# A change to a kernel

A Trainium2 kernel in raw Bass. Each change is traced through the code before it is run; then its result is given, and at the end why.

## The kernel

This version passes the check below. Parts that the changes do not touch are left out, as marked.

~~~python
from contextlib import ExitStack
import numpy as np
import concourse.bass as bass
import concourse.mybir as mybir
from concourse.alu_op_type import AluOpType as ALU
F32 = mybir.dt.float32
BF16 = mybir.dt.bfloat16
I8 = mybir.dt.int8
I32 = mybir.dt.int32
ACT = mybir.ActivationFunctionType
AX_X = mybir.AxisListType.X
P = 128
BATCH, SEQ, EMBED = 8, 1024, 256
HEADS, KV_HEADS, HEAD_DIM = 16, 8, 16
GROUP = HEADS // KV_HEADS
TOKENS = BATCH * SEQ
TILES = TOKENS // P
UNITS = BATCH * KV_HEADS
BLOCKS = SEQ // P
HALF = SEQ // 2
EC = EMBED // P
PARTS = 3
QK_CHUNKS = 3
STRIP = 32
STRIPS = P // STRIP
PAIRS = ((3, 0, 0, 0, 1), (2, 1, 0, 0, 1), (1, 2, 0, 0, 0))
SPLIT_ROWS = sum(p[0] for p in PAIRS) * HEAD_DIM
ALIBI_ROWS = 3 * BLOCKS
ROW_K = SPLIT_ROWS + ALIBI_ROWS
# ... lines 30 to 32 left out
MAXIMA = MAX_ROWS * GROUP * BLOCKS
LN_EPS = 1e-5
Q_EPS = 1e-6
Q_MAX = 127.0
ROUND = 12582912.0
SCALE = HEAD_DIM ** -0.5
PREP_AHEAD = 11
X_AHEAD = PREP_AHEAD + 3
NORMED = 3
TOKEN = 4
MEAN, VAR, RSTD, XINV = range(TOKEN)
SCALES = 4
OUT_BEHIND = 9
BANKS = 3
RING = 32
TURN = 32
QUARTER = SEQ // 4
# ... lines 50 to 55 stand in the diff
        made=0 < u and u - 1 + PREP_AHEAD < TILES,
        normed=u + 1 + PREP_AHEAD < TILES,
        stats=u + 2 + PREP_AHEAD < TILES,
        prev=u > 0,
        proj=u >= OUT_BEHIND,
        next_x=u + X_AHEAD < TILES,
        next_att=u + 1 >= OUT_BEHIND,
        row_heads=max(0, min(GROUP, UNITS - 1 - u)),
        row_set=u + 3 < UNITS,
        last=u == UNITS - 1,
    )
# ... lines 67 to 81 left out
SET_LOADS = (1 + GROUP) * len(PAIRS) + 1
WHOLE_SET = SET_LOADS + 1
# ... lines 84 to 97 left out
def build(nc, x, x_t, wqk_t, wv_t, wo_t, w8_t, w_scale, bias_attn, bias_lin, q_alibi, k_alibi, diag,
          eye, parts_dram, token_dram, att_dram, out):
    ctx = ExitStack()
    with ctx:
        def sb(name, shape, dt=F32):
            return ctx.enter_context(nc.sbuf_tensor(name, shape, dt))
        def sem(name):
            return ctx.enter_context(nc.semaphore(name))
        wqk = sb("wqk", [P, EC, QK_CHUNKS * P])
        wv = sb("wv", [P, EC, P])
        wo = sb("wo", [P, EC, EMBED])
        w8_words = sb("w8_words", [P, EC, EMBED // 4], I32)
        w8 = sb("w8", [P, EC, EMBED], BF16)
        wscale = sb("wscale", [P, EMBED])
        bias = sb("bias", [P, EMBED])
        bias2 = sb("bias2", [P, EMBED])
        eye_f = sb("eye_f", [P, P])
        eye_b = sb("eye_b", [P, P], BF16)
# ... lines 116 to 121 stand in the diff
        xn = sb("xn", [P, NORMED, EMBED])
        amax = sb("amax", [P, 2, 1])
        xscale = sb("xscale", [P, SCALES, 1])
        xt = sb("xt", [P, SCALES, EC, P])
        xt_step = sb("xt_step", [P, 2, EC, P])
        xround = sb("xround", [P, EMBED])
        xq = sb("xq", [P, 2, EMBED], BF16)
        xn_t = sb("xn_t", [P, 2, EC, P])
        xq_t = sb("xq_t", [P, 2, EC, P], BF16)
        rest = sb("rest", [P, 2, QK_CHUNKS * P])
        parts = sb("parts", [P, 2, PARTS, QK_CHUNKS * P], BF16)
        qk = sb("qk", [P, 2, QK_CHUNKS * P])
        lin = sb("lin", [P, 2, EMBED])
        proj = sb("proj", [P, 2, EMBED])
        v_all = sb("v_all", [P, RING, P])
        k_set = sb("k_set", [P, SETS, SEQ], BF16)
        q_set = sb("q_set", [P, SETS, GROUP, SEQ], BF16)
# ... lines 139 to 143 left out
        neg_max_t = sb("neg_max_t", [MAXIMA, P], BF16)
        probs = sb("probs", [P, PBUFS, GROUP, SEQ])
# ... lines 146 to 149 left out
        att_t = sb("att_t", [P, 2, EC, P])
        att_last = sb("att_last", [P, EC, SEQ])
        out_tile = sb("out_tile", [P, 2, EMBED])
        ps_row = [ctx.enter_context(nc.psum_tensor(f"ps_row{i}", [P, SEQ], F32)) for i in range(2)]
# ... lines 154 to 166 stand in the diff
            banks = [ps_row[i][:, h * HALF:(h + 1) * HALF] for i in range(2) for h in range(2)]
# ... lines 168 to 179 stand in the diff
        token_loaded = [sem(f"token_loaded{i}") for i in range(2)]
# ... lines 181 to 183 left out
        stats_ready = sem("stats_ready")
        rstd_ready = sem("rstd_ready")
        xn_ready = sem("xn_ready")
        xscale_ready = sem("xscale_ready")
        xq_ready = sem("xq_ready")
# ... lines 189 to 194 stand in the diff
        middle_ready = sem("middle_ready")
        low_ready = sem("low_ready")
        parts_stored = [sem(f"parts_stored{i}") for i in range(2)]
        xq_turned = sem("xq_turned")
        xq_t_ready = sem("xq_t_ready")
        lin_made = sem("lin_made")
        lin_scaled = sem("lin_scaled")
        base_ready = sem("base_ready")
        set_loaded = [sem(f"set_loaded{i}") for i in range(SETS)]
# ... lines 204 to 207 left out
        max_turned = sem("max_turned")
        max_t_ready = sem("max_t_ready")
# ... lines 210 to 221 left out
        att_last_loaded = [sem(f"att_last_loaded{i}") for i in range(EC)]
        lin_weighted = sem("lin_weighted")
        projected = sem("projected")
# ... lines 225 to 231 stand in the diff
                eng.wait_ge(s, value)
        def wait_filled(eng, *item):
            eng.wait_ge(ring_filled, PLACE[item] + 1)
        def wait_freed(eng, *item):
# ... lines 236 to 255 stand in the diff
            def load_x(t):
                sp.dma_start(base[:, t % RING, :],
# ... lines 258 to 273 stand in the diff
                        src = parts_dram[bass.ds(row, HEAD_DIM), part:part + (n if step else 1),
# ... lines 275 to 290 stand in the diff
                else:
                    wait_freed(sp, u - 1, "maxima")
                sp.dma_start(q_set[ROW_K:COL_K, slot, :, :].rearrange(
# ... lines 294 to 303 left out
            def load_att_t(t, par):
                wait(sp, att_stored, 16 * GROUP * (t // BLOCKS + 1) * BLOCKS)
                if t >= 2:
# ... lines 307 to 326 stand in the diff
            sp.dma_start(near_bias[:, :, :], diag.rearrange("g p n -> p g n")).then_inc(
                near_loaded, 16)
            def load_xt(t):
                if t >= PREP_AHEAD + SCALES:
                    sp.wait_ge(xt_shifted, t - SCALES - PREP_AHEAD + 1)
# ... lines 332 to 342 stand in the diff
                    sp.wait_ge(xt_scaled, t - 2 - PREP_AHEAD + 1)
                sp.dma_start(token_b[:, t % 2, :, :].rearrange("p n j -> p (n j)"),
                             token_dram[t:t + 1, :, :].rearrange("a n j -> a (n j)").broadcast_to(
                                 [P, TOKEN * P])).then_inc(token_loaded[t % 2], 16)
# ... lines 347 to 358 stand in the diff
            load_token(PREP_AHEAD)
            place_max(0, 0)
            def unit(u, f):
# ... lines 362 to 367 left out
                if f["normed"]:
# ... lines 369 to 374 stand in the diff
                    tiles = min(u + PREP_AHEAD, TILES)
                    wait_parts(tiles, tiles % 2)
                    if u > 0:
                        wait_filled(sp, u - 1, BLOCKS - 1, GROUP - 1, 1)
# ... lines 379 to 386 stand in the diff
                wait(sp, out_ready, t + 1)
# ... lines 388 to 404 left out
        def _(pool):
            pool.memset(half_pow[:, :], -0.5).then_inc(consts_made, 1)
            pool.memset(v_unit[:, :, :, HEAD_DIM + 1:V_COLS], 0.0).then_inc(consts_made, 1)
            pool.memset(v_unit[:, :, :, HEAD_DIM:HEAD_DIM + 1], 1.0).then_inc(consts_made, 1)
            pool.wait_ge(consts_made, 3)
# ... lines 410 to 453 stand in the diff
                wait_freed(pool, u, c, GROUP - 1, 1)
                here = probs[:, c % PBUFS, :, c * P:(c + 1) * P]
                pool.tensor_tensor(here, here, near[:, u % KV_HEADS, :].rearrange(
                    "p (e n) -> p e n", e=GROUP), ALU.mult).then_inc(weighted, 1)
# ... lines 458 to 490 left out
            def keep_rounded(t):
# ... lines 492 to 495 left out
                pool.tensor_scalar(xq_t[:, t % 2, :, :].rearrange("p c n -> p (c n)"),
                                   xround[:, :], -ROUND, -Q_MAX - 1, ALU.add,
# ... lines 498 to 504 stand in the diff
                                   ALU.subtract).then_inc(rest_ready, 1)
            def split_middle(t):
                pool.wait_ge(rest_ready, t + 1)
                pool.tensor_copy(parts[:, t % 2, 1, :], rest[:, t % 2, :]).then_inc(
                    middle_ready, 1)
                find_low(t, t % 2)
            def weigh_linear(t):
                wait_lin_kept(pool, t)
# ... lines 513 to 522 stand in the diff
            def unit(u, f):
                t = u + PREP_AHEAD
                for c in range(BLOCKS):
# ... lines 526 to 540 left out
                    if c == 5 and not f["last"]:
                        pool.wait_ge(v_kept, ((u + 1) // KV_HEADS + 1) * BLOCKS)
                        gather_v(u + 1, (u + 1) % 2)
                    if c == 6 and f["stats"]:
# ... lines 545 to 550 stand in the diff
        @block.vector
        def _(dve):
            def x_at(t):
                return base[:, t % RING, :]
            def find_stats(t, par):
                wait(dve, rstd_ready, 2 * (t - 1))
                dve.bn_stats(stats[:, par, :], x_at(t)).then_inc(stats_ready, 1)
# ... lines 558 to 631 stand in the diff
                    wait(dve, max_split, 2 * (u - 1))
                dve.tensor_reduce(row_max[:, par, e, qb:qb + 1], ps_row[qb % 2][:, :], AX_X,
# ... lines 634 to 700 left out
            turn_pv(UNITS - 1)
# ... lines 702 to 708 stand in the diff
                                  ALU.add).then_inc(last_ready, 1)
        @block.scalar
# ... lines 711 to 754 stand in the diff
                wait_filled(act, u, c, e, h)
                act.activation(probs[:, c % PBUFS, e, h * HALF:(h + 1) * HALF],
                               ring_bank(u, c, e, h), ACT.Exp, scale=SCALE).then_inc(ring_freed, 1)
            def keep_qkv_whole(u):
# ... lines 759 to 763 left out
                act.activation(qk[:, t % 2, :], bank[:, 0:QK_CHUNKS * P], ACT.Copy).then_inc(
                    ring_freed, 1)
            def keep_outputs(u, f):
                bank = ring_bank(u, "outputs")
# ... lines 768 to 774 stand in the diff
                if f["proj"]:
                    done = u - OUT_BEHIND
                    wait(act, out_ready, done - 1)
                    act.activation(proj[:, done % 2, :], bank[:, EMBED:2 * EMBED],
# ... lines 779 to 784 left out
            def unit(u, f):
                for c in range(BLOCKS):
# ... lines 787 to 791 left out
                    if c == 1:
                        if f["made"] or f["proj"]:
# ... lines 794 to 851 stand in the diff
                    mm = pe.matmul(to[at, :], weights[:, at], moving, start=start, stop=stop)
                return mm
            def row_block(u, slot, e, qb):
                wait(pe, row_max_found, BLOCKS * (GROUP * u + e) + qb - 1)
                q = q_set[0:ROW_K, slot, e, qb * P:(qb + 1) * P]
                for h in range(2):
                    here = ps_row[qb % 2][:, h * HALF:(h + 1) * HALF]
                    mm = in_strips(here, q, k_set[0:ROW_K, slot, h * HALF:(h + 1) * HALF], True,
                                   True)
                mm.then_inc(row_scores, 1)
            def turn_max(u, bank):
                pe.wait_ge(max_split, 2 * (u + 1))
                return pe.transpose(max_turn(bank), neg_max[:, :, :].rearrange("p m a -> p (m a)"),
# ... lines 865 to 883 stand in the diff
            def col_half(u, c, e, h):
                bank, slot = take_bank(u, c, e, h), u % SETS
                in_strips(bank, k_set[0:COL_K, slot, c * P:(c + 1) * P],
# ... lines 887 to 977 left out
def kernel(**inputs):
# ... lines 979 to 1002 left out
    parts_dram = nc.dram_tensor("parts_dram", (P, PARTS, QK_CHUNKS * TOKENS), BF16).ap()
    token_dram = nc.dram_tensor("token_dram", (TILES, P, TOKEN), F32).ap()
    att_dram = nc.dram_tensor("att_dram", (EMBED, TOKENS), F32).ap()
# ... lines 1006 to 1009 left out
~~~

## The check

Each version is built for the chip and then run in the instruction-level simulator with its race detector on. The run must end, and the outputs must be finite and agree with the reference within bounds. A version can fail by a data race, a semaphore race, a deadlock, NaN or inf, wrong values, a read of memory that it has not written, or a refusal by the build. The simulator fills memory that was never written with NaN and refuses most reads of bytes that still belong to an earlier tile.

## Change 1, to the kernel above

~~~diff
--- before.py
+++ after.py
@@ -50,6 +50,9 @@
 PBUFS = 4
 SETS = 4
 SLOTS = 2 * BLOCKS
+FIRST_PARTS = 4
+FIRST_X = (0, 1, 4, 8, X_AHEAD)
+FIRST_ROWS = 2 * len(PAIRS) + 1
 def flags_of(u):
     return dict(
         turned=u + PREP_AHEAD < TILES,
@@ -116,6 +119,10 @@
         half_pow = sb("half_pow", [P, 1])
         base = sb("base", [P, RING, EMBED])
         stats = sb("stats", [P, 2, 6])
+        token_first = sb("token_first", [P, PREP_AHEAD, TOKEN])
+        amax_first = sb("amax_first", [P, PREP_AHEAD])
+        xscale_first = sb("xscale_first", [P, PREP_AHEAD])
+        lin_first = sb("lin_first", [P, PREP_AHEAD, EMBED])
         token = sb("token", [P, SCALES, TOKEN])
         token_b = sb("token_b", [P, 2, P, TOKEN])
         var = sb("var", [P, 2])
@@ -154,13 +161,28 @@
         ps_ring = [ctx.enter_context(nc.psum_tensor(f"ps_ring{i}", [P, HALF], F32))
                    for i in range(BANKS)]
         ps_pv = ctx.enter_context(nc.psum_tensor("ps_pv", [P, HALF], F32))
+        spare = probs[:, :, :, :].rearrange("p b e n -> p (b e n)")
+        xn_first = spare[:, 0:PREP_AHEAD * EMBED].rearrange("p (t n) -> p t n", n=EMBED)
+        xn_t_first = spare[:, PREP_AHEAD * EMBED:2 * PREP_AHEAD * EMBED].rearrange(
+            "p (t c n) -> p t c n", c=EC, n=P)
+        parts_more = spare[:, 2 * PREP_AHEAD * EMBED:2 * PREP_AHEAD * EMBED + PARTS * QK_CHUNKS * P]
+        parts_more = parts_more.bitcast(BF16).rearrange("p (b m n) -> p b m n", b=2, m=PARTS)
+        def token_of(t):
+            return token_first[:, t, :] if t < PREP_AHEAD else token[:, t % SCALES, :]
+        def xn_of(t):
+            return xn_first[:, t, :] if t < PREP_AHEAD else xn[:, t % NORMED, :]
+        def parts_of(t):
+            if t < PREP_AHEAD and t % FIRST_PARTS >= 2:
+                return parts_more[:, t % 2, :, :]
+            return parts[:, t % 2, :, :]
         early = [(ps_row[i][:, 0:HALF], ps_row[i][:, HALF:SEQ]) for i in range(2)]
         def ring_bank(*item):
             return ps_ring[PLACE[item] % BANKS][:, :]
         def max_turn(bank):
             return bank.bitcast(BF16)[0:MAXIMA, 0:P]
-        def xq_turn(bank):
-            return bank.bitcast(BF16)[:, 2 * EMBED:3 * EMBED]
+        first_v = ps_ring[0][:, 0:P]
+        first_turned = ps_ring[1][:, :].bitcast(BF16)[:, 0:EMBED]
+        first_lin = ps_pv[:, 0:EMBED]
         def turned_blocks():
             return pv_turned[:, :].rearrange("p (i k c) -> p i k c", i=2, c=TURN)
         def last_bank(t):
@@ -168,12 +190,21 @@
             banks += [ps_ring[0], ps_ring[1], ps_pv, ps_ring[2]]
             return banks[t % BLOCKS][:, 0:EMBED]
         eye_loaded = sem("eye_loaded")
-        qkv_weights_loaded = sem("qkv_weights_loaded")
+        wv_loaded = sem("wv_loaded")
         consts_loaded = sem("consts_loaded")
         alibi_loaded = sem("alibi_loaded")
         consts_made = sem("consts_made")
         w8_ready = sem("w8_ready")
-        first_x_loaded = [sem(f"first_x_loaded{i}") for i in range(2)]
+        first_x_loaded = [sem(f"first_x_loaded{i}") for i in range(len(FIRST_X) - 1)]
+        wqk_loaded = sem("wqk_loaded")
+        w8_loaded = sem("w8_loaded")
+        first_rows_loaded = sem("first_rows_loaded")
+        first_parts_stored = [sem(f"first_parts_stored{i}") for i in range(FIRST_PARTS)]
+        first_amax_ready = sem("first_amax_ready")
+        first_scale_ready = sem("first_scale_ready")
+        first_lin_ready = sem("first_lin_ready")
+        first_lin_weighted = sem("first_lin_weighted")
+        first_base_ready = sem("first_base_ready")
         x_loaded = sem("x_loaded")
         xt_loaded = [sem(f"xt_loaded{i}") for i in range(2)]
         token_stored = sem("token_stored")
@@ -189,6 +220,7 @@
         xn_turned = sem("xn_turned")
         xn_t_ready = sem("xn_t_ready")
         qkv_made = sem("qkv_made")
+        v_made = sem("v_made")
         v_kept = sem("v_kept")
         high_ready = sem("high_ready")
         rest_ready = sem("rest_ready")
@@ -225,7 +257,7 @@
         out_ready = sem("out_ready")
         last_ready = sem("last_ready")
         out_stored = [sem(f"out_stored{i}") for i in range(2)]
-        CONSTS = 16 * 5
+        CONSTS = 16 * 4
         ALIBI = 16
         def wait(eng, s, value):
             if value > 0:
@@ -236,20 +268,23 @@
             eng.wait_ge(ring_freed, PLACE[item] + 1)
         def wait_lin_kept(eng, t):
             u = t - PREP_AHEAD + 1
-            if t < PREP_AHEAD:
-                wait(eng, lin_scaled, t + 1)
-            elif flags_of(u)["proj"]:
-                eng.wait_ge(lin_scaled, PREP_AHEAD + u - OUT_BEHIND + 1)
+            if flags_of(u)["proj"]:
+                eng.wait_ge(lin_scaled, u - OUT_BEHIND + 1)
             else:
                 wait_freed(eng, u, "outputs")
         def run_units(unit):
             for u in range(UNITS):
                 unit(u, flags_of(u))
         def set_count(u, slot, loads):
-            return 16 * (WHOLE_SET * ((u - slot) // SETS) + loads)
-        def staggered(step):
-            for k in range(PREP_AHEAD + 1):
-                step(k if k < PREP_AHEAD else None, k - 1 if k else None, k % 2)
+            return 16 * (WHOLE_SET * ((u - slot) // SETS) + loads - (0 if slot else FIRST_ROWS))
+        def wait_stored(eng, t):
+            if t < PREP_AHEAD:
+                wait(eng, first_parts_stored[t % FIRST_PARTS], 16 * (t // FIRST_PARTS))
+            elif t < PREP_AHEAD + 2:
+                i = t % 2
+                eng.wait_ge(first_parts_stored[i], 16 * len(range(i, PREP_AHEAD, FIRST_PARTS)))
+            else:
+                eng.wait_ge(parts_stored[t % 2], 16 * ((t - PREP_AHEAD) // 2))
         block = ctx.enter_context(nc.Block())
         @block.sync
         def _(sp):
@@ -258,16 +293,20 @@
                              x[bass.ds(t * P, P), :]).then_inc(x_loaded, 16)
             def store_parts(t, par):
                 wait(sp, low_ready, t + 1)
+                stored = (first_parts_stored[t % FIRST_PARTS] if t < PREP_AHEAD
+                          else parts_stored[t % 2])
                 sp.dma_start(parts_dram.rearrange("p m (c t) -> p (m c) t", c=QK_CHUNKS)[
                     :, :, bass.ds(t * P, P)],
-                    parts[:, par, :, :].rearrange("p m (c n) -> p (m c) n", n=P)).then_inc(
-                        parts_stored[par], 16)
+                    parts_of(t).rearrange("p m (c n) -> p (m c) n", n=P)).then_inc(stored, 16)
             def wait_parts(tiles, par):
-                wait(sp, parts_stored[0], 16 * ((tiles + par) // 2))
-                wait(sp, parts_stored[1], 16 * ((tiles - par) // 2))
+                for i in range(FIRST_PARTS):
+                    wait(sp, first_parts_stored[i],
+                         16 * len(range(i, min(tiles, PREP_AHEAD), FIRST_PARTS)))
+                for t in (PREP_AHEAD, PREP_AHEAD + 1):
+                    wait(sp, parts_stored[t % 2], 16 * len(range(t, tiles, 2)))
             def load_set(u, slot):
                 g, tok = u % KV_HEADS, (u // KV_HEADS) * SEQ
-                def rows(dst, chunk, row, pick):
+                def rows(dst, chunk, row, pick, loaded=set_loaded[slot]):
                     at = 0
                     for n, q_part, q_step, k_part, k_step in PAIRS:
                         part, step = (q_part, q_step) if pick == "q" else (k_part, k_step)
@@ -275,16 +314,21 @@
                                          bass.ds(chunk * TOKENS + tok, SEQ)]
                         if not step:
                             src = src.broadcast_to([HEAD_DIM, n, SEQ])
-                        sp.dma_start(dst[at:at + n * HEAD_DIM, :], src).then_inc(
-                            set_loaded[slot], 16)
+                        sp.dma_start(dst[at:at + n * HEAD_DIM, :], src).then_inc(loaded, 16)
                         at += n * HEAD_DIM
                 pairs = KV_HEADS // (QK_CHUNKS - 1)
-                rows(k_set[:, slot, :], QK_CHUNKS - 1, g * HEAD_DIM, "k")
+                rows(k_set[:, slot, :], QK_CHUNKS - 1, g * HEAD_DIM, "k",
+                     first_rows_loaded if u == 0 else set_loaded[slot])
                 for e in range(GROUP):
-                    rows(q_set[:, slot, e, :], g // pairs, (g % pairs * GROUP + e) * HEAD_DIM, "q")
+                    rows(q_set[:, slot, e, :], g // pairs, (g % pairs * GROUP + e) * HEAD_DIM, "q",
+                         first_rows_loaded if u == 0 and e == 0 else set_loaded[slot])
+                if u >= SETS - 1:
+                    load_alibi(u, slot)
+            def load_alibi(u, slot):
+                g = u % KV_HEADS
                 sp.dma_start(k_set[SPLIT_ROWS:COL_K, slot, :],
                              k_alibi[bass.ds(g, 1), :, :].rearrange("a r s -> (a r) s")).then_inc(
-                                 set_loaded[slot], 16)
+                                 first_rows_loaded if u == 0 else set_loaded[slot], 16)
             def place_max(u, slot):
                 if u == 0:
                     sp.wait_ge(max_t_ready, 1)
@@ -307,20 +351,23 @@
                     wait_filled(sp, t - 2 + OUT_BEHIND, "outputs")
                 sp.dma_start(att_t[:, par, :, :], att_dram[:, bass.ds(t * P, P)].rearrange(
                     "(c p) n -> p c n", p=P)).then_inc(att_t_loaded[par], 16)
-            sp.dma_start(base[:, 0, :], x[0:P, :]).then_inc(first_x_loaded[0], 16)
+            def load_first_x(i):
+                a, b = FIRST_X[i:i + 2]
+                sp.dma_start(base[:, a:b, :],
+                             x[a * P:b * P, :].rearrange("(t p) d -> p t d", p=P)).then_inc(
+                                 first_x_loaded[i], 16)
+            load_first_x(0)
             sp.dma_start(eye_f[:, :], eye).then_inc(eye_loaded, 16)
-            for dst, src in ((wqk, wqk_t), (wv, wv_t)):
-                sp.dma_start(dst[:, :, :], src.rearrange("(c p) n -> p c n", p=P)).then_inc(
-                    qkv_weights_loaded, 16)
-            sp.dma_start(base[:, 1:X_AHEAD, :],
-                         x[P:X_AHEAD * P, :].rearrange("(t p) d -> p t d", p=P)).then_inc(
-                             first_x_loaded[1], 16)
-            for dst, src in ((w8_words, w8_t), (wo, wo_t)):
-                sp.dma_start(dst[:, :, :], src.rearrange("(c p) n -> p c n", p=P)).then_inc(
-                    consts_loaded, 16)
-            for dst, src in ((wscale, w_scale), (bias, bias_attn), (bias2, bias_lin)):
-                sp.dma_start(dst[:, :], src.unsqueeze(0).broadcast_to([P, EMBED])).then_inc(
-                    consts_loaded, 16)
+            load_first_x(1)
+            sp.dma_start(wqk[:, :, :], wqk_t.rearrange("(c p) n -> p c n", p=P)).then_inc(
+                wqk_loaded, 16)
+            load_first_x(2)
+            load_first_x(3)
+            sp.dma_start(w8_words[:, :, :], w8_t.rearrange("(c p) n -> p c n", p=P)).then_inc(
+                w8_loaded, 16)
+            sp.dma_start(wv[:, :, :], wv_t.rearrange("(c p) n -> p c n", p=P)).then_inc(wv_loaded, 16)
+            for u in range(SETS - 1):
+                load_alibi(u, u)
             sp.dma_start(q_set[SPLIT_ROWS:ROW_K, :, :, :].rearrange("r s e n -> r s (e n)"),
                          q_alibi.rearrange("r e n -> r (e n)").unsqueeze(1).broadcast_to(
                              [ALIBI_ROWS, SETS, GROUP * SEQ])).then_inc(alibi_loaded, 16)
@@ -332,11 +379,11 @@
                 sp.dma_start(xt[:, t % SCALES, :, :], x_t[:, t * P:(t + 1) * P].rearrange(
                     "(c p) n -> p c n", p=P)).then_inc(xt_loaded[t % 2], 16)
             def store_token(t):
-                sp.wait_ge(xscale_ready, 3 * (t + 1))
+                sp.wait_ge(xscale_ready, 3 * (t - PREP_AHEAD + 1))
                 if t >= PREP_AHEAD + 1:
                     sp.wait_ge(token_stored, 16 * (t - PREP_AHEAD))
                 sp.dma_start(token_dram[t, :, :],
-                             token[:, t % SCALES, :]).then_inc(token_stored, 16)
+                             token_of(t)).then_inc(token_stored, 16)
             def load_token(t):
                 sp.wait_ge(token_stored, 16 * (t - PREP_AHEAD + 1))
                 if t >= PREP_AHEAD + 2:
@@ -347,12 +394,22 @@
             def next_x(t):
                 wait(sp, x_loaded, 16 * (t - X_AHEAD))
                 load_x(t)
-            for t in range(BLOCKS):
+            for t in range(3):
+                store_parts(t, t % 2)
+            for dst, src in ((wscale, w_scale), (bias, bias_attn), (bias2, bias_lin)):
+                sp.dma_start(dst[:, :], src.unsqueeze(0).broadcast_to([P, EMBED])).then_inc(
+                    consts_loaded, 16)
+            store_parts(3, 1)
+            sp.dma_start(wo[:, :, :], wo_t.rearrange("(c p) n -> p c n", p=P)).then_inc(
+                consts_loaded, 16)
+            for t in range(4, BLOCKS):
                 store_parts(t, t % 2)
             wait_parts(BLOCKS, 0)
-            for u in range(3):
+            load_set(0, 0)
+            for t in range(BLOCKS, PREP_AHEAD):
+                store_parts(t, t % 2)
+            for u in range(1, SETS - 1):
                 load_set(u, u)
-                store_parts(BLOCKS + u, (BLOCKS + u) % 2)
             for t in (PREP_AHEAD, PREP_AHEAD + 1):
                 load_xt(t)
             store_token(PREP_AHEAD)
@@ -369,6 +426,8 @@
                     store_token(u + 1 + PREP_AHEAD)
                 if f["made"]:
                     store_parts(u - 1 + PREP_AHEAD, (u - 1 + PREP_AHEAD) % 2)
+                if f["next_att"]:
+                    load_att_t(u + 1 - OUT_BEHIND, (u + 1 - OUT_BEHIND) % 2)
                 if not f["last"]:
                     place_max(u + 1, (u + 1) % SETS)
                 if f["row_set"]:
@@ -379,8 +438,6 @@
                     load_set(u + 3, (u + 3) % SETS)
                 if f["normed"]:
                     load_token(u + 1 + PREP_AHEAD)
-                if f["next_att"]:
-                    load_att_t(u + 1 - OUT_BEHIND, (u + 1 - OUT_BEHIND) % 2)
                 if f["proj"]:
                     store_out(u - OUT_BEHIND, (u - OUT_BEHIND) % 2)
             def store_out(t, par):
@@ -410,44 +467,58 @@
             def find_rstd(t, par):
                 wait(pool, stats_ready, 2 * (t + 1))
                 wait(pool, xn_ready, t - 1)
-                pool.tensor_scalar(var[:, par:par + 1], token[:, t % SCALES, VAR:VAR + 1], LN_EPS,
+                pool.tensor_scalar(var[:, par:par + 1], token_of(t)[:, VAR:VAR + 1], LN_EPS,
                                    1.0, ALU.add, ALU.mult).then_inc(rstd_ready, 1)
                 wait(pool, rstd_ready, 2 * t + 1)
-                pool.tensor_tensor(token[:, t % SCALES, RSTD:RSTD + 1], var[:, par:par + 1],
+                pool.tensor_tensor(token_of(t)[:, RSTD:RSTD + 1], var[:, par:par + 1],
                                    half_pow[:, :], ALU.pow).then_inc(rstd_ready, 1)
             def find_low(t, par):
                 wait(pool, middle_ready, t + 1)
-                pool.tensor_tensor(parts[:, par, 2, :], rest[:, par, :], parts[:, par, 1, :],
+                pool.tensor_tensor(parts_of(t)[:, 2, :], rest[:, par, :], parts_of(t)[:, 1, :],
                                    ALU.subtract).then_inc(low_ready, 1)
-            def add_linear(t, par):
+            def add_linear(t, linear, ready, count):
                 here = base[:, t % RING, :]
-                wait_lin_kept(pool, t)
-                pool.tensor_tensor(here, here, bias[:, :], ALU.add).then_inc(base_ready, 1)
-                wait(pool, base_ready, 2 * t + 1)
-                pool.tensor_tensor(here, here, lin[:, par, :], ALU.add).then_inc(base_ready, 1)
+                pool.tensor_tensor(here, here, bias[:, :], ALU.add).then_inc(ready, 1)
+                wait(pool, ready, 2 * count + 1)
+                pool.tensor_tensor(here, here, linear, ALU.add).then_inc(ready, 1)
+            def add_first_linear(t):
+                here = lin_first[:, t, :]
+                pool.wait_ge(first_lin_ready, t + 1)
+                pool.tensor_tensor(here, here, wscale[:, :], ALU.mult).then_inc(
+                    first_lin_weighted, 1)
+                pool.wait_ge(first_lin_weighted, t + 1)
+                add_linear(t, here, first_base_ready, t)
+            def quantise(t):
+                pool.wait_ge(first_scale_ready, 2 if t < BLOCKS else 4)
+                wait(pool, xq_ready, 2 * t)
+                pool.tensor_scalar(xround[:, :], xn_of(t), token_of(t)[:, XINV:XINV + 1], ROUND,
+                                   ALU.mult, ALU.add).then_inc(xq_ready, 1)
+                pool.wait_ge(xq_ready, 2 * t + 1)
+                wait(pool, xq_turned, t - 1)
+                pool.tensor_scalar(xq[:, t % 2, :], xround[:, :], -ROUND, Q_MAX, ALU.add,
+                                   ALU.min).then_inc(xq_ready, 1)
             def gather_v(u, par):
                 wait(pool, pv_done, BLOCKS * (u - 1))
                 src = v_all[:, bass.ds((u // KV_HEADS) % (RING // BLOCKS) * BLOCKS, BLOCKS),
                             bass.ds(u % KV_HEADS * HEAD_DIM, HEAD_DIM)]
                 pool.tensor_copy(v_unit[:, par, :, 0:HEAD_DIM], src).then_inc(v_unit_ready, 1)
-            find_rstd(0, 0)
-            def first_step(new, old, par):
-                if new is not None and not new == PREP_AHEAD - 1:
-                    find_rstd(new + 1, 1 - par)
-                if old is None:
-                    pool.wait_ge(consts_loaded, CONSTS)
-                    pool.tensor_tensor(bias[:, :], bias[:, :], bias2[:, :], ALU.add).then_inc(
-                        consts_made, 1)
-                    pool.wait_ge(consts_made, 4)
-                else:
-                    find_low(old, 1 - par)
-                    add_linear(old, 1 - par)
-            staggered(first_step)
+            for t in range(3):
+                find_rstd(t, t % 2)
+            for t in range(PREP_AHEAD):
+                if t + 3 < PREP_AHEAD:
+                    find_rstd(t + 3, (t + 3) % 2)
+                find_low(t, t % 2)
             for t in (PREP_AHEAD, PREP_AHEAD + 1):
                 find_rstd(t, t % 2)
+            for t in range(PREP_AHEAD):
+                quantise(t)
+            pool.wait_ge(consts_loaded, CONSTS)
+            pool.tensor_tensor(bias[:, :], bias[:, :], bias2[:, :], ALU.add).then_inc(
+                consts_made, 1)
+            pool.wait_ge(consts_made, 4)
+            pool.wait_ge(v_kept, BLOCKS)
             gather_v(0, 0)
             pool.wait_ge(near_ready, 1)
-            pool.wait_ge(xq_ready, 2 * PREP_AHEAD)
             pool.wait_ge(qkv_made, PREP_AHEAD)
             pool.wait_ge(lin_made, PREP_AHEAD)
             def weigh_near(u, c):
@@ -498,7 +569,7 @@
                                    ALU.max).then_inc(xq_t_ready, 1)
             def split_high(t):
                 wait_freed(pool, t - PREP_AHEAD + 1, "qkv")
-                wait(pool, parts_stored[t % 2], 16 * (t // 2))
+                wait_stored(pool, t)
                 pool.tensor_copy(parts[:, t % 2, 0, :], qk[:, t % 2, :]).then_inc(high_ready, 1)
                 pool.wait_ge(high_ready, t + 1)
                 pool.tensor_tensor(rest[:, t % 2, :], qk[:, t % 2, :], parts[:, t % 2, 0, :],
@@ -513,10 +584,13 @@
                 pool.tensor_tensor(lin[:, t % 2, :], lin[:, t % 2, :], wscale[:, :],
                                    ALU.mult).then_inc(lin_weighted, 1)
                 pool.wait_ge(lin_weighted, t - PREP_AHEAD + 1)
-                add_linear(t, t % 2)
+                add_linear(t, lin[:, t % 2, :], base_ready, t - PREP_AHEAD)
             def finish(t):
                 wait_freed(pool, t + OUT_BEHIND, "outputs")
-                pool.wait_ge(base_ready, 2 * (t + 1))
+                if t < PREP_AHEAD:
+                    pool.wait_ge(first_base_ready, 2 * (t + 1))
+                else:
+                    pool.wait_ge(base_ready, 2 * (t - PREP_AHEAD + 1))
                 wait(pool, out_stored[t % 2], 16 * (t // 2))
                 pool.tensor_tensor(out_tile[:, t % 2, :], proj[:, t % 2, :], base[:, t % RING, :],
                                    ALU.add).then_inc(out_ready, 1)
@@ -545,6 +619,8 @@
                         find_rstd(t + 2, t % 2)
                     if c == 6 and f["turned"]:
                         keep_rounded(t)
+                    if c == 6 and u < PREP_AHEAD:
+                        add_first_linear(u)
                     if c == 7 and f["proj"]:
                         finish(u - OUT_BEHIND)
             run_units(unit)
@@ -558,74 +634,68 @@
                 wait(dve, stats_ready, 2 * t + 1)
                 if t >= PREP_AHEAD + SCALES:
                     dve.wait_ge(token_stored, 16 * (t - SCALES - PREP_AHEAD + 1))
-                dve.bn_aggr(token[:, t % SCALES, MEAN:VAR + 1], stats[:, par, :]).then_inc(stats_ready, 1)
+                dve.bn_aggr(token_of(t)[:, MEAN:VAR + 1], stats[:, par, :]).then_inc(stats_ready, 1)
             def normalise(t, par):
                 dve.wait_ge(stats_ready, 2 * t + 2)
                 dve.wait_ge(rstd_ready, 2 * (t + 1))
-                wait(dve, xq_ready, 2 * min(t - NORMED + 1, PREP_AHEAD))
-                wait(dve, xn_turned, min(t - NORMED + 1, PREP_AHEAD))
-                dve.tensor_scalar(xn[:, t % NORMED, :], x_at(t),
-                                  token[:, t % SCALES, MEAN:MEAN + 1],
-                                  token[:, t % SCALES, RSTD:RSTD + 1], ALU.subtract,
+                dve.tensor_scalar(xn_of(t), x_at(t), token_of(t)[:, MEAN:MEAN + 1],
+                                  token_of(t)[:, RSTD:RSTD + 1], ALU.subtract,
                                   ALU.mult).then_inc(xn_ready, 1)
+            def find_first_largest(t):
+                dve.wait_ge(xn_ready, t + 1)
+                dve.tensor_reduce(amax_first[:, t:t + 1], xn_of(t), AX_X, ALU.max,
+                                  apply_absolute_value=True).then_inc(first_amax_ready, 1)
+            def find_first_scales(a, b, count):
+                dve.wait_ge(first_amax_ready, b)
+                dve.tensor_scalar(xscale_first[:, a:b], amax_first[:, a:b], Q_EPS, 1.0 / Q_MAX,
+                                  ALU.max, ALU.mult).then_inc(first_scale_ready, 1)
+                dve.wait_ge(first_scale_ready, count + 1)
+                dve.reciprocal(token_first[:, a:b, XINV:XINV + 1].rearrange("p t j -> p (t j)"),
+                               xscale_first[:, a:b]).then_inc(first_scale_ready, 1)
             def find_largest(t, par):
                 dve.wait_ge(xn_ready, t + 1)
                 dve.tensor_reduce(amax[:, par, :], xn[:, t % NORMED, :], AX_X, ALU.max,
                                   apply_absolute_value=True).then_inc(xscale_ready, 1)
             def find_scale(t, par):
-                dve.wait_ge(xscale_ready, 3 * t + 1)
-                if t >= SCALES:
+                n = t - PREP_AHEAD
+                dve.wait_ge(xscale_ready, 3 * n + 1)
+                if n >= SCALES:
                     wait_lin_kept(dve, t - SCALES)
                 dve.tensor_scalar(xscale[:, t % SCALES, :], amax[:, par, :], Q_EPS, 1.0 / Q_MAX, ALU.max,
                                   ALU.mult).then_inc(xscale_ready, 1)
-                dve.wait_ge(xscale_ready, 3 * t + 2)
+                dve.wait_ge(xscale_ready, 3 * n + 2)
                 dve.reciprocal(token[:, t % SCALES, XINV:XINV + 1], xscale[:, t % SCALES, :]).then_inc(xscale_ready, 1)
-            def quantise(t, par):
-                dve.wait_ge(xscale_ready, 3 * (t + 1))
-                wait(dve, xq_ready, 2 * t)
-                dve.tensor_scalar(xround[:, :], xn[:, t % NORMED, :], token[:, t % SCALES, XINV:XINV + 1], ROUND, ALU.mult,
-                                  ALU.add).then_inc(xq_ready, 1)
-                dve.wait_ge(xq_ready, 2 * t + 1)
-                wait(dve, xq_turned, t - 1)
-                dve.tensor_scalar(xq[:, par, :], xround[:, :], -ROUND, Q_MAX, ALU.add,
-                                  ALU.min).then_inc(xq_ready, 1)
             def find_rest(t, par, bank):
                 dve.wait_ge(high_ready, t + 1)
                 wait(dve, low_ready, t - 1)
-                dve.tensor_tensor(rest[:, par, :], bank[:, 0:QK_CHUNKS * P], parts[:, par, 0, :],
+                dve.tensor_tensor(rest[:, par, :], bank[:, 0:QK_CHUNKS * P], parts_of(t)[:, 0, :],
                                   ALU.subtract).then_inc(rest_ready, 1)
-            def scale_lin(t, par, bank):
-                dve.wait_ge(lin_made, t + 1)
-                wait(dve, base_ready, 2 * (t - 1))
-                dve.scalar_tensor_tensor(out=lin[:, par, :], in0=bank[:, 0:EMBED],
-                                         scalar=xscale[:, t % SCALES, :], in1=wscale[:, :], op0=ALU.mult,
-                                         op1=ALU.mult).then_inc(lin_scaled, 1)
-            dve.wait_ge(first_x_loaded[0], 16)
-            find_stats(0, 0)
+            def first_stats(t):
+                if t in FIRST_X:
+                    dve.wait_ge(first_x_loaded[FIRST_X.index(t)], 16)
+                find_stats(t, t % 2)
+            first_stats(0)
             normalise(0, 0)
             dve.wait_ge(eye_loaded, 16)
             dve.tensor_copy(eye_b[:, :], eye_f[:, :]).then_inc(w8_ready, 1)
-            def first_step(new, old, par):
-                following = new is not None and new != PREP_AHEAD - 1
-                if old is None:
-                    dve.wait_ge(first_x_loaded[1], 16)
-                if following:
-                    find_stats(new + 1, 1 - par)
-                if old is not None:
-                    find_rest(old, 1 - par, early[1 - par][1])
-                if new is not None:
-                    find_largest(new, par)
-                    find_scale(new, par)
-                    quantise(new, par)
-                if old is not None:
-                    scale_lin(old, 1 - par, early[1 - par][0])
-                else:
-                    dve.wait_ge(consts_loaded, CONSTS)
-                    dve.tensor_copy(w8[:, :, :], w8_words[:, :, :].bitcast(I8)).then_inc(
-                        w8_ready, 1)
-                if following:
-                    normalise(new + 1, 1 - par)
-            staggered(first_step)
+            first_stats(1)
+            normalise(1, 1)
+            first_stats(2)
+            find_first_largest(0)
+            find_first_largest(1)
+            for t in range(PREP_AHEAD):
+                if t + 2 < PREP_AHEAD:
+                    normalise(t + 2, t % 2)
+                if t + 3 < PREP_AHEAD:
+                    first_stats(t + 3)
+                if t + 2 < PREP_AHEAD:
+                    find_first_largest(t + 2)
+                find_rest(t, t % 2, early[t % 2][1])
+                if t == BLOCKS - 2:
+                    find_first_scales(0, BLOCKS, 0)
+            find_first_scales(BLOCKS, PREP_AHEAD, 2)
+            dve.wait_ge(w8_loaded, 16)
+            dve.tensor_copy(w8[:, :, :], w8_words[:, :, :].bitcast(I8)).then_inc(w8_ready, 1)
             def reduce_block(u, par, e, qb):
                 dve.wait_ge(row_scores, BLOCKS * (GROUP * u + e) + qb + 1)
                 if e == 0 and qb == 0:
@@ -702,7 +772,7 @@
             find_rsum(UNITS - 1)
             norm(UNITS - 1)
             turn_back(UNITS - 1)
-            dve.wait_ge(base_ready, 2 * TILES)
+            dve.wait_ge(base_ready, 2 * (TILES - PREP_AHEAD))
             for t in range(TILES - OUT_BEHIND, TILES):
                 dve.wait_ge(projected, t - (TILES - OUT_BEHIND) + 1)
                 dve.tensor_tensor(base[:, t % RING, :], last_bank(t), base[:, t % RING, :],
@@ -711,44 +781,53 @@
         def _(act):
             def keep_xn_t(t, bank):
                 act.wait_ge(xn_turned, t + 1)
-                wait(act, qkv_made, t - 1)
-                act.activation(xn_t[:, t % 2, :, :].rearrange("p c n -> p (c n)"), bank[:, 0:EMBED],
-                               ACT.Copy).then_inc(xn_t_ready, 1)
-            def keep_qkv(t, par, bank):
+                act.activation(xn_t_first[:, t, :, :].rearrange("p c n -> p (c n)"),
+                               bank[:, 0:EMBED], ACT.Copy).then_inc(xn_t_ready, 1)
+            def find_high(t, bank):
                 act.wait_ge(qkv_made, t + 1)
-                act.activation(v_all[:, t % RING, :],
-                               bank[:, QK_CHUNKS * P:], ACT.Copy).then_inc(v_kept, 1)
-                wait(act, parts_stored[par], 16 * ((t - par) // 2))
-                act.activation(parts[:, par, 0, :], bank[:, 0:QK_CHUNKS * P],
+                wait_stored(act, t)
+                act.activation(parts_of(t)[:, 0, :], bank[:, 0:QK_CHUNKS * P],
                                ACT.Copy).then_inc(high_ready, 1)
             def find_middle(t, par):
                 act.wait_ge(rest_ready, t + 1)
-                act.activation(parts[:, par, 1, :], rest[:, par, :], ACT.Copy).then_inc(
+                act.activation(parts_of(t)[:, 1, :], rest[:, par, :], ACT.Copy).then_inc(
                     middle_ready, 1)
-            def keep_xq_t(t, bank):
-                act.wait_ge(xq_turned, t + 1)
-                wait(act, lin_made, t - 1)
-                act.activation(xq_t[:, t % 2, :, :].rearrange("p c n -> p (c n)"),
-                               bank.bitcast(BF16)[:, 0:EMBED], ACT.Copy).then_inc(xq_t_ready, 1)
-            def first_step(new, old, par):
-                if old is not None:
-                    keep_xq_t(old, early[1 - par][0])
-                if new is not None:
-                    keep_xn_t(new, early[par][0])
-                if old is not None:
-                    find_middle(old, 1 - par)
-                if new is not None:
-                    keep_qkv(new, par, early[par][1])
-            staggered(first_step)
-            def keep_first_max():
-                act.wait_ge(max_turned, 1)
-                act.activation(neg_max_t[:, :], max_turn(ps_ring[0][:, :]),
-                               ACT.Copy).then_inc(max_t_ready, 1)
+            for t in range(2):
+                keep_xn_t(t, early[t % 2][0])
+            for t in range(PREP_AHEAD):
+                find_high(t, early[t % 2][1])
+                if t + 2 < PREP_AHEAD:
+                    keep_xn_t(t + 2, early[t % 2][0])
+                find_middle(t, t % 2)
             act.wait_ge(near_loaded, 16)
             act.activation(near[:, :, :].rearrange("p g n -> p (g n)"),
                            near_bias[:, :, :].rearrange("p g n -> p (g n)"), ACT.Exp,
                            scale=SCALE).then_inc(near_ready, 1)
-            keep_first_max()
+            def keep_xq_t(t):
+                act.wait_ge(xq_turned, t + 1)
+                wait(act, lin_made, t - 1)
+                act.activation(xq_t[:, t % 2, :, :].rearrange("p c n -> p (c n)"),
+                               first_turned, ACT.Copy).then_inc(xq_t_ready, 1)
+            def keep_v(t):
+                act.wait_ge(v_made, t + 1)
+                act.activation(v_all[:, t % RING, :], first_v,
+                               ACT.Copy).then_inc(v_kept, 1)
+            def keep_first_lin(t):
+                act.wait_ge(lin_made, t + 1)
+                act.activation(lin_first[:, t, :], first_lin, ACT.Copy,
+                               scale=xscale_first[:, t:t + 1]).then_inc(first_lin_ready, 1)
+            def keep_first_max():
+                act.wait_ge(max_turned, 1)
+                act.activation(neg_max_t[:, :], max_turn(ps_ring[2][:, :]),
+                               ACT.Copy).then_inc(max_t_ready, 1)
+            for t in range(PREP_AHEAD):
+                if t == BLOCKS:
+                    keep_first_max()
+                keep_v(t)
+                keep_xq_t(t)
+                if t > 0:
+                    keep_first_lin(t - 1)
+            keep_first_lin(PREP_AHEAD - 1)
             def exps(u, c, e, h):
                 if e == 0 and h == 0:
                     wait(act, pv_done, BLOCKS * u + c - PBUFS + 1)
@@ -768,7 +847,7 @@
                 wait_filled(act, u, "outputs")
                 if f["made"]:
                     t = u + PREP_AHEAD - 1
-                    act.wait_ge(base_ready, 2 * (t - 1))
+                    wait(act, base_ready, 2 * (t - 1 - PREP_AHEAD))
                     act.activation(lin[:, t % 2, :], bank[:, 0:EMBED], ACT.Copy,
                                    scale=xscale[:, t % SCALES, :]).then_inc(
                                        lin_scaled if f["proj"] else ring_freed, 1)
@@ -794,58 +873,60 @@
                             keep_outputs(u, f)
                         if f["made"]:
                             keep_qkv_whole(u)
-            act.wait_ge(qkv_made, PREP_AHEAD)
-            act.wait_ge(lin_made, PREP_AHEAD)
+            for i in range(2, FIRST_PARTS):
+                act.wait_ge(first_parts_stored[i], 16 * len(range(i, PREP_AHEAD, FIRST_PARTS)))
             run_units(unit)
         @block.tensor
         def _(pe):
-            def turn_xn(t, par, bank):
+            def turn_xn(t, bank):
                 pe.wait_ge(xn_ready, t + 1)
+                wait(pe, xn_t_ready, t - 1)
                 for c in range(EC):
-                    mm = pe.transpose(bank[:, c * P:(c + 1) * P], xn[:, t % NORMED, c * P:(c + 1) * P],
+                    mm = pe.transpose(bank[:, c * P:(c + 1) * P], xn_of(t)[:, c * P:(c + 1) * P],
                                       eye_f[:, :])
                 mm.then_inc(xn_turned, 1)
-            def make_qkv(t, bank):
+            def make_qk(t, bank):
                 pe.wait_ge(xn_t_ready, t + 1)
+                wait(pe, rest_ready, t - 1)
                 for m in range(QK_CHUNKS):
                     for c in range(EC):
-                        pe.matmul(bank[:, m * P:(m + 1) * P], wqk[:, c, m * P:(m + 1) * P],
-                                  xn_t[:, t % 2, c, :], start=(c == 0), stop=(c == EC - 1))
+                        mm = pe.matmul(bank[:, m * P:(m + 1) * P], wqk[:, c, m * P:(m + 1) * P],
+                                       xn_t_first[:, t, c, :], start=(c == 0), stop=(c == EC - 1))
+                mm.then_inc(qkv_made, 1)
+            pe.wait_ge(eye_loaded, 16)
+            for t in range(2):
+                turn_xn(t, early[t % 2][0])
+            pe.wait_ge(wqk_loaded, 16)
+            for t in range(PREP_AHEAD):
+                make_qk(t, early[t % 2][1])
+                if t + 2 < PREP_AHEAD:
+                    turn_xn(t + 2, early[t % 2][0])
+            def make_v(t):
+                wait(pe, v_kept, t)
                 for c in range(EC):
-                    mm = pe.matmul(bank[:, QK_CHUNKS * P:], xn_t[:, t % 2, c, :], wv[:, c, :],
+                    mm = pe.matmul(first_v, xn_t_first[:, t, c, :],
+                                   wv[:, c, :], start=(c == 0), stop=(c == EC - 1))
+                mm.then_inc(v_made, 1)
+            def turn_xq(t):
+                pe.wait_ge(xq_ready, 2 * (t + 1))
+                wait(pe, xq_t_ready, t)
+                for c in range(EC):
+                    mm = pe.transpose(first_turned[:, c * P:(c + 1) * P],
+                                      xq[:, t % 2, c * P:(c + 1) * P], eye_b[:, :])
+                mm.then_inc(xq_turned, 1)
+            def make_first_lin(t):
+                pe.wait_ge(xq_t_ready, t + 1)
+                wait(pe, first_lin_ready, t)
+                for c in range(EC):
+                    mm = pe.matmul(first_lin, xq_t[:, t % 2, c, :], w8[:, c, :],
                                    start=(c == 0), stop=(c == EC - 1))
-                mm.then_inc(qkv_made, 1)
-            def turn_xq(t, par, bank):
-                pe.wait_ge(xq_ready, 2 * (t + 1))
-                for c in range(EC):
-                    mm = pe.transpose(bank.bitcast(BF16)[:, c * P:(c + 1) * P],
-                                      xq[:, par, c * P:(c + 1) * P], eye_b[:, :])
-                mm.then_inc(xq_turned, 1)
-            def make_lin(t, bank):
-                pe.wait_ge(xq_t_ready, t + 1)
-                for c in range(EC):
-                    mm = pe.matmul(bank[:, 0:EMBED], xq_t[:, t % 2, c, :], w8[:, c, :], start=(c == 0),
-                                   stop=(c == EC - 1))
                 mm.then_inc(lin_made, 1)
-            pe.wait_ge(eye_loaded, 16)
-            pe.wait_ge(w8_ready, 1)
-            def first_step(new, old, par):
-                if old is not None:
-                    turn_xq(old, 1 - par, early[1 - par][0])
-                if new is not None:
-                    wait(pe, lin_scaled, new - 1)
-                    turn_xn(new, par, early[par][0])
-                if old is not None:
-                    make_lin(old, early[1 - par][0])
-                else:
-                    pe.wait_ge(qkv_weights_loaded, 32)
-                if new is not None:
-                    wait(pe, rest_ready, new - 1)
-                    make_qkv(new, early[par][1])
-                if old is None:
-                    pe.wait_ge(consts_loaded, CONSTS)
-                    pe.wait_ge(w8_ready, 2)
-            staggered(first_step)
+            def first_others(t):
+                if t < PREP_AHEAD:
+                    make_v(t)
+                    turn_xq(t)
+                if 0 < t <= PREP_AHEAD:
+                    make_first_lin(t - 1)
             def in_strips(to, weights, moving, start, stop):
                 for j in range(STRIPS):
                     at = slice(STRIP * j, STRIP * (j + 1))
@@ -865,19 +946,28 @@
                                     eye_b[:, :])
             def wait_row_set(u, slot):
                 pe.wait_ge(set_loaded[slot], set_count(u, slot, SET_LOADS))
-            pe.wait_ge(lin_scaled, PREP_AHEAD)
             pe.wait_ge(rest_ready, PREP_AHEAD)
             pe.wait_ge(alibi_loaded, ALIBI)
-            wait_row_set(0, 0)
+            pe.wait_ge(first_rows_loaded, 16 * FIRST_ROWS)
+            pe.wait_ge(wv_loaded, 16)
+            pe.wait_ge(w8_ready, 2)
             for e in range(GROUP):
+                if e == GROUP - 1:
+                    wait_row_set(0, 0)
                 for qb in range(BLOCKS):
                     row_block(0, 0, e, qb)
+                    if qb % 2 == 1:
+                        first_others((e * BLOCKS + qb) // 2)
             wait_row_set(1, 1)
             for qb in range(BLOCKS):
                 row_block(1, 1, 0, qb)
                 if qb == 1:
-                    turn_max(0, ps_ring[0][:, :]).then_inc(max_turned, 1)
+                    turn_max(0, ps_ring[2][:, :]).then_inc(max_turned, 1)
+                if qb % 2 == 1:
+                    first_others((GROUP * BLOCKS + qb) // 2)
             pe.wait_ge(max_t_ready, 1)
+            pe.wait_ge(first_lin_ready, PREP_AHEAD)
+            pe.wait_ge(consts_loaded, CONSTS)
             def take_bank(*item):
                 wait(pe, ring_freed, PLACE[item] - BANKS + 1)
                 return ring_bank(*item)
~~~

### Trace

1. The hunks, in order.
   - Constants FIRST_PARTS, FIRST_X, FIRST_ROWS.
   - New SBUF: token_first, amax_first, xscale_first, lin_first.
   - Views of `probs` (xn_first, xn_t_first, parts_more); selectors token_of, xn_of, parts_of; PSUM views first_v (ps_ring[0]), first_turned (ps_ring[1]), first_lin (ps_pv).
   - Semaphores are split and added; CONSTS goes from 80 to 64.
   - wait_lin_kept, set_count and wait_stored are rewritten; staggered goes.
   - SP: store_parts, wait_parts, load_set/load_alibi, load_first_x, start order, load_att_t moved earlier.
   - Pool: quantise comes over from DVE; add_first_linear and new base_ready counts.
   - DVE: first statistics, largest values and scales; scale_lin goes.
   - ACT and PE: q/k first, with v, xq and linear interleaved with the first row blocks; first maxima move to ps_ring[2].

2. Space of the views. `spare` is PBUFS·GROUP·SEQ = 8192 fp32. xn_first takes 0..2816, xn_t_first 2816..5632, parts_more 1152 words to 6784. Its bf16 view has 2304 = 2·3·384 elements. All fits. New SBUF is 176+44+44+11264 bytes per partition. Buffers with left-out shapes prevent a total; the printed shapes show no excess.

3. Do exps overwrite the views too early? ACT first waits `first_parts_stored[i]` for i=2,3: tiles 2,6,10 give 48 and tiles 3,7 give 32. Before that, keep_first_lin(10) waits lin_made 11. That follows xq_ready 22, so Pool has read xn_first[10], and DVE's reductions precede first_scale_ready 4, which Pool awaited. make_v's reads of xn_t_first end before v_made 11, which keep_v(10) awaited. Every reader of the views is finished.

4. Parts slots. Tiles 0,1,2,3 use parts0, parts1, more0, more1. Tile 4 returns to parts0 and waits first_parts_stored[0] ≥ 16; tile 10 uses more0 and waits [2] ≥ 32. Tile 11 writes parts1, last used by 9, and waits [1] ≥ 48 (1,5,9). Tile 12 waits [0] ≥ 48 (0,4,8). Tile 13 waits parts_stored[1] ≥ 16, which is tile 11. Could two stores in flight share a count? Store 4 needs low_ready 5, after find_high(4) has waited for store 0, so no. wait_parts(8) asks 32 of each; at u=5, tiles=16, it asks parts_stored[1] 48 (11,13,15) and [0] 32 (12,14). These match.

5. Set counts. FIRST_ROWS is 7: three k loads, three q loads for e=0, one alibi load. set_loaded[0] then gets 3 for e=1; set_count(0,0,10) = 16·(10−7) = 48. With the maxima load it reaches 64; u=4 expects 16·(11+10−7) = 224 = 64+160. Slots 1 and 2 get one early alibi load and nine rows, 160. u=3 loads its own alibi. PE waits first_rows_loaded 112 before e=0 and 48 before e=1. The arithmetic holds.

6. The q/k prologue. PE turns 0 and 1, then make_qk(0), turn_xn(2), and so on. turn_xn(2) needs xn_t_ready 1; make_qk(2) needs rest_ready 1. ACT goes find_high(0), keep_xn_t(2), find_middle(0). DVE performs normalise(2), stats(3), largest(2), then find_rest(0). Pool runs find_rstd(0..2), then find_rstd(3) and find_low(0). Does this cycle? normalise(2) needs rstd_ready 6, made up front; find_rstd(3) needs stats_ready 8, issued before find_rest(0). find_rest(2) needs low_ready 1, after find_rstd(3). At the end, make_qk(10) needs rest_ready 9. No loop. `rest` reuse is held by low_ready, which implies the middle copy is done. find_rest waits high_ready, so ACT and DVE do not read a bank together.

7. The interleaved phase. Indices are 0..3 in e=0, 4..7 in e=1, 8..11 in unit 1; index 11 makes only linear 10. At index 1 PE waits v_kept 1, xq_ready 4, xq_t_ready 1, then makes linear 0; ACT at t=1 keeps v 1, xq 1, linear 0. At t=8 ACT first waits max_turned; PE issues turn_max after row block qb=1, before first_others(8), so the orders agree. make_first_lin(7) needs first_lin_ready 7, kept by ACT at t=7. xq_t reuse waits lin_made t−1, and xq reuse waits xq_turned t−1.

8. Does Pool hold PE up for ever? Quantise comes after find_rstd(12), which waits stats_ready 26 from DVE. DVE's start for tiles 11 and 12 is left out; the printed lines show no cycle. After quantise, Pool waits CONSTS 64: three broadcasts plus wo, issued by SP after stores 0..3. It waits v_kept 8, reached at index 7 before turn_max. lin_made 11 needs turn_max and hence max_split, whose producer is also left out; Pool has no printed split call there.

9. PSUM handover. Row blocks enter ps_row after rest_ready 11; keep_xn_t reads ended by xn_t_ready 11, which make_qk(10) awaited. Before units PE waits max_t_ready and first_lin_ready 11. Is ps_ring[0] free? keep_v(10) is two ACT instructions earlier; the Trainium skill's PSUM page calls the ScalarE queue strict FIFO. ps_ring[1] is covered by xq_t_ready 11. Thus ps_pv, ring 0, 1 and 2 are all released.

10. Scales. At t=6 tiles 0..8 have largest values, so amax count 8 is met. The first call gives scale counts 1,2, the second 3,4. quantise(t<8) waits 2, later tiles 4. Can the rearrange of `token_first[:, a:b, XINV:XINV + 1]` merge? j has size 1, so the result is one dimension of step 4, a representable pattern. GpSimd's operands are all in SBUF, as its lack of a PSUM port requires.

11. Steady counts. xscale_ready starts at tile 11: 3·(t−11)+1 and +2, and store_token asks 3·(t−10). xscale reuse at t=15 waits tile 11's outputs at u=1. lin_scaled rises only from u=9, where the wait is 1. lin slot reuse waits base_ready 2·(t−12). finish(11) asks 2; the end asks 106 = 2·53. finish(0) at u=9 asks first_base_ready 2, made at u=0. normalise loses its xn reuse waits, but tiles 0..10 no longer use xn.

12. load_att_t ahead of place_max: at u=8 SP waits all eight units' att stores. Unit 8 itself needs neither place_max(9) nor load_set(11), since row_blocks there reach set 10 at most, loaded at u=7. The att store's issuer is left out; nothing printed ties it to the later SP lines.

13. Weighing: no fault follows from the printed code. The riskiest access is exps overwriting the probs views, closed by the first_parts_stored waits and lin_made 11. The remaining doubt is the left-out start order on DVE and the size-1 merge. The forecast is a pass.

Verdict before the run: it passes the check (chance of passing: 77 in 100).

### Result

The version passed the check. It also gave the right result on a Trainium2 chip.

## Why change 1 passed

A near version failed with a data race:

~~~text
PsumBankConflict: PSUM bank conflict (core 0): Activation READ(ps_ring0) and the earlier PE WRITE(ps_ring0) both use PSUM bank 4, partitions 0-31, and nothing orders them: the earlier instruction is PE instruction #108 and engine Activation is only synchronized with PE instructions through #106.
Prior Instruction I-15734 :  PE Matmult out=[dt.bfloat16@ps_ring0_set+896:[[1024, 128], [1, 128]]] in=[dt.bfloat16@eye_b_set:[[128, 128], [1, 128]], dt.bfloat16@xq_set+128:[[512, 128], [1, 128]]] start_tensor_calc=True stop_tensor_calc=True is_transpose=True tile_size=(128, 128) tile_position=(0, 0)  update:S[xq_turned]++1
[cut]
~~~

From that version to this one:

~~~diff
--- before.py
+++ after.py
@@ -181,8 +181,7 @@
         def max_turn(bank):
             return bank.bitcast(BF16)[0:MAXIMA, 0:P]
-        def first_bank(t):
-            return ps_ring[t % 2][:, :]
-        def xq_turn(bank):
-            return bank.bitcast(BF16)[:, 3 * EMBED:4 * EMBED]
+        first_v = ps_ring[0][:, 0:P]
+        first_turned = ps_ring[1][:, :].bitcast(BF16)[:, 0:EMBED]
+        first_lin = ps_pv[:, 0:EMBED]
         def turned_blocks():
             return pv_turned[:, :].rearrange("p (i k c) -> p i k c", i=2, c=TURN)
@@ -809,12 +808,12 @@
                 wait(act, lin_made, t - 1)
                 act.activation(xq_t[:, t % 2, :, :].rearrange("p c n -> p (c n)"),
-                               xq_turn(first_bank(t)), ACT.Copy).then_inc(xq_t_ready, 1)
+                               first_turned, ACT.Copy).then_inc(xq_t_ready, 1)
             def keep_v(t):
                 act.wait_ge(v_made, t + 1)
-                act.activation(v_all[:, t % RING, :], first_bank(t)[:, EMBED:EMBED + P],
+                act.activation(v_all[:, t % RING, :], first_v,
                                ACT.Copy).then_inc(v_kept, 1)
             def keep_first_lin(t):
                 act.wait_ge(lin_made, t + 1)
-                act.activation(lin_first[:, t, :], first_bank(t)[:, 0:EMBED], ACT.Copy,
+                act.activation(lin_first[:, t, :], first_lin, ACT.Copy,
                                scale=xscale_first[:, t:t + 1]).then_inc(first_lin_ready, 1)
             def keep_first_max():
@@ -904,20 +903,21 @@
                     turn_xn(t + 2, early[t % 2][0])
             def make_v(t):
-                wait(pe, v_kept, t - 1)
-                wait(pe, first_lin_ready, t - 1)
+                wait(pe, v_kept, t)
                 for c in range(EC):
-                    mm = pe.matmul(first_bank(t)[:, EMBED:EMBED + P], xn_t_first[:, t, c, :],
+                    mm = pe.matmul(first_v, xn_t_first[:, t, c, :],
                                    wv[:, c, :], start=(c == 0), stop=(c == EC - 1))
                 mm.then_inc(v_made, 1)
             def turn_xq(t):
                 pe.wait_ge(xq_ready, 2 * (t + 1))
+                wait(pe, xq_t_ready, t)
                 for c in range(EC):
-                    mm = pe.transpose(xq_turn(first_bank(t))[:, c * P:(c + 1) * P],
+                    mm = pe.transpose(first_turned[:, c * P:(c + 1) * P],
                                       xq[:, t % 2, c * P:(c + 1) * P], eye_b[:, :])
                 mm.then_inc(xq_turned, 1)
             def make_first_lin(t):
                 pe.wait_ge(xq_t_ready, t + 1)
+                wait(pe, first_lin_ready, t)
                 for c in range(EC):
-                    mm = pe.matmul(first_bank(t)[:, 0:EMBED], xq_t[:, t % 2, c, :], w8[:, c, :],
+                    mm = pe.matmul(first_lin, xq_t[:, t % 2, c, :], w8[:, c, :],
                                    start=(c == 0), stop=(c == EC - 1))
                 mm.then_inc(lin_made, 1)
~~~

The place most easily broken is the prologue's PSUM use, where PE writes v, the turned xq and the linear product while ACT evacuates them. The PSUM skill page states that TensorE and another engine on one bank and quadrant at once collide, at disjoint columns too, so the guard must be per bank.

The near version put all three of a tile in one bank, `ps_ring[t % 2]`, at different columns. After `make_v(t)`, `turn_xq(t)` could write that same bank while `keep_v(t)` read it, and `keep_v` waits only `v_made`. The message names that kind of pair: an ACT read of ps_ring0 against the PE transpose that raises xq_turned, PE #108, with ACT synchronized only through #106. The reading instruction is not printed; `keep_v` is likely.

Here each product has its own bank: `first_v` in ps_ring[0], `first_turned` in ps_ring[1], `first_lin` in ps_pv. Each single bank is handed back before its next write: `wait(pe, v_kept, t)`, `wait(pe, xq_t_ready, t)`, `wait(pe, first_lin_ready, t)`. ACT reads each only after v_made, xq_turned or lin_made reaches t + 1. The first maxima go to ps_ring[2], apart from all three. The chip run also gave the right result.

The trace in hindsight. The forecast was right, but the deciding hazard, one bank shared by three products, was barely tested: step 7 lists `v_kept` 1, `xq_t_ready` 1 and `first_lin_ready` 7, which come from the three per-tile waits, but only as counts that must be reachable, and step 9 treats only the release of the banks before the units. Neither asks whether, within the prologue, PE can write one product into a bank while ACT reads another.

Step 12's "row_blocks there reach set 10 at most" holds as far as the printed lines go. Unit 8's row blocks serve the next units; the printed `row_block(1, 1, 0, qb)` before unit 0 and `row_heads` from `UNITS - 1 - u` put the reach at set 10, loaded at u=7, so that number stands; its "needs neither place_max(9)" rests on left-out lines.

Three slips do not touch the verdict. Step 1 calls `wait_stored` rewritten, but the diff adds it new. Step 8 has all four CONSTS loads issued after stores 0..3, but the three broadcasts are issued before `store_parts(3, 1)` and only wo comes after it. Step 9 counts `keep_v(10)` as two ACT instructions earlier, but it is three before `keep_first_lin(10)`, with `keep_xq_t(10)` and `keep_first_lin(9)` between; the order it needs holds.

Steps 2, 8 and 12 lean on unprinted shapes or code; the pass settles space, the size-1 merge and those starts.

To carry over. When a change lets PE fill and ACT empty several products in PSUM, check per bank and quadrant, not per column, that every PE write is ordered after ACT's last read there, and every ACT read after PE's last write there.
